# A change to a kernel

A Trainium2 kernel in raw Bass. Each change is traced through the code before it is run; then its result is given, and at the end why.

## The kernel

This version passes the check below. Parts that the changes do not touch are left out, as marked.

~~~python
from contextlib import ExitStack
import numpy as np
import concourse.bass as bass
from concourse import mybir
P = 128
F32 = mybir.dt.float32
I32 = mybir.dt.int32
U8 = mybir.dt.uint8
BF16 = mybir.dt.bfloat16
F16 = mybir.dt.float16
ALU = mybir.AluOpType
ACT = mybir.ActivationFunctionType
AX_X = mybir.AxisListType.X
EPS = 1e-5
SLOPE = 0.2
FAR = 1e30
BANK = 512
WIN = 42
U = 4
Q4 = 4
MAX_COUNT = 255.0
def build(nc, x, src, dst, edge_weight, W1, b1, Wt, bt, W2, b2, W, a, identity, below, spare, steps, out):
    N, D = x.shape
    E = src.shape[0]
    H = W1.shape[1]
    NT = (N + P - 1) // P
    REST = N - (NT - 1) * P
# ... lines 28 to 33 left out
    NC = -(-(N + WIN) // 4) * 4
    ROWS_IN = 100
    CI = ET // ROWS_IN
    W_ROW = H + 1
# ... lines 38 to 40 left out
    acc_src = [nc.dram_tensor(f"acc_src_{u}", (N + EP, W_ROW), F32, kind="Internal").ap() for u in range(U)]
    acc_dst = nc.dram_tensor("acc_dst", (N + EP, W_ROW), F32, kind="Internal").ap()
# ... lines 43 to 50 left out
    def rows(t):
        return P if t < NT - 1 else REST
    with ExitStack() as ctx:
        def sb(name, shape, dt=F32):
            return ctx.enter_context(nc.sbuf_tensor(name, shape, dt))
        def sem(name):
            return ctx.enter_context(nc.semaphore(name))
        ident = sb("ident", [P, P])
        x_sb = sb("x_sb", [P, NT, D])
        w2_sb = sb("w2_sb", [H, 2 * D])
        b2_row = sb("b2_row", [P, 2 * D])
        w_sb = sb("w_sb", [D, D])
        a_row = sb("a_row", [P, 2 * D])
        stats = sb("stats", [P, NT, 6])
        mean_var = sb("mean_var", [P, NT, 2])
        std = sb("std", [P, NT, 1])
        rstd = sb("rstd", [P, NT, 1])
        until_nodes = ctx.enter_context(ExitStack())
        accT = until_nodes.enter_context(nc.sbuf_tensor("accT", [H, NC], F32, side="right"))
        cnt_row = until_nodes.enter_context(nc.sbuf_tensor("cnt_row", [1, NC], F32, side="right"))
        until_summed = ctx.enter_context(ExitStack())
        edges = until_summed.enter_context(nc.sbuf_tensor("edges", [EP, 6, ET], F32, side="right"))
# ... lines 73 to 76 left out
        psum = [ctx.enter_context(nc.psum_tensor(f"ps{i}", [P, BANK], F32)) for i in range(8)]
# ... lines 78 to 82 left out
        std_ready = sem("std_ready")
        var_ready = sem("var_ready")
        h_ready = sem("h_ready")
# ... lines 86 to 90 left out
        class Chain:
            def __init__(self):
                self.n = 0
            def __call__(self, eng, ins):
                self.n += 1
# ... lines 96 to 102 stand in the diff
            for t in range(NT):
                last = dve.bn_aggr(mean_var[:, t, :], stats[:, t, :])
# ... lines 105 to 117 stand in the diff
            h_sb = esb("h_sb", [P, NT, D])
            w1a = esb("w1a", [D + 1, H])
            w1b = esb("w1b", [D, H])
            hT = esb("hT", [D + 1, NT, P])
            BT = 5
# ... lines 123 to 152 left out
            with nc.Block() as block:
# ... lines 154 to 201 left out
                def _(sp):
# ... lines 203 to 243 left out
                    for b in range(NT // BT):
# ... lines 245 to 250 left out
                        ):
                            lo = b * BT * P
                            whole = BT if b < NT // BT - 1 else BT - 1
                            sp.dma_start(table[lo:lo + whole * P, :].rearrange("(t p) h -> p t h", p=P),
                                         of[:, 0:whole, :]).then_inc(stored[q], 16)
                            n += 1
                            if whole < BT:
                                sp.dma_start(table[lo + whole * P:N, :], of[0:REST, whole, :]).then_inc(stored[q], 16)
                                n += 1
                        assert n == STORES or b == NT // BT - 1
                    last = (NT // BT - 1) % 2
                    for q in range(2):
                        batches = (NT // BT + 1 - q) // 2
                        sp.wait_ge(stored[q], 16 * STORES * (batches + (q == last)))
                @block.gpsimd
                def _(pool):
                    pool.memset(accT[:, :], 0.0).then_inc(zeros_set, 1)
                    pool.memset(cnt_row[:, :], 0.0)
                    pool.memset(cols[:, :, :].rearrange("p t n -> p (t n)").bitcast(I32), 0)
                @block.scalar
                def _(act):
                    act.wait_ge(var_ready, 1)
                    nc.scalar.activation(std[:, :, :], mean_var[:, :, 1:2], ACT.Sqrt).then_inc(std_ready, 1)
# ... lines 274 to 283 left out
                    for acc in acc_src:
                        for k in range(2):
                            act.dma_start(acc.rearrange("(k p c) w -> k p (c w)", k=2, p=EP)[k], accT[0:EP, 0:(N + EP) // EP // 2 * W_ROW])\
                                .then_inc(zeroed, 16)
                            n += 1
                    for k in range(3):
                        act.dma_start(q_parts[k][N:NC, :], accT[0:NC - N, 0:H // 2].bitcast(BF16))\
# ... lines 291 to 293 left out
                    act.wait_ge(zeroed, 16 * n)
                @block.vector
                def _(dve):
                    dve.memset(x_sb[:, NT - 1, :], 0.0).then_inc(tail_set, 1)
# ... lines 298 to 304 stand in the diff
                    dve.wait_ge(w_ready, 1)
                    split(dve, raw[:, 2, :], t_rest[:, :], [t_3[:, k, :] for k in range(3)]).then_inc(w_ready, 1)
                    for t in range(NT):
                        dve.wait_ge(hT_ready, t + 1)
                        dve.tensor_copy(hT[0:D, t, :], psum[t % 2][0:D, 0:P]).then_inc(hT_used, 1)
                        if t >= 1:
                            copy_pq(dve, t - 1)
                    copy_pq(dve, NT - 1)
                    place_edges(dve)
                @block.tensor
                def _(pe):
                    pe.wait_ge(loaded, 160)
                    pe.wait_ge(h_ready, 1)
                    for t in range(NT + 1):
                        if t < NT:
                            if t >= 2:
                                pe.wait_ge(hT_used, t - 1)
                            pe.transpose(psum[t % 2][0:D, 0:P], h_sb[:, t, :], ident[:, :]).then_inc(hT_ready, 1)
# ... lines 323 to 332 left out
                    for k in range(3):
                        for c in range(0, CI, U):
# ... lines 335 to 337 left out
                            for v in range(U):
                                last = pe.transpose(psum[4 + n % 4][0:EP, v * ROWS_IN:(v + 1) * ROWS_IN],
                                                    raw[:, k, (c + v) * EP:(c + v + 1) * EP],
                                                    ident[0:ROWS_IN, 0:ROWS_IN])
                            last.then_inc(turned, 1)
# ... lines 343 to 352 left out
        with ExitStack() as mid:
            def msb(name, shape, dt=F32):
                return mid.enter_context(nc.sbuf_tensor(name, shape, dt))
            def msem(name):
                return mid.enter_context(nc.semaphore(name))
# ... lines 358 to 385 left out
            AT_CNT, AT_MULT = 64, 128
            PER = -(-NT // 3)
            CHUNKS = [(b, min(PER, NT - b)) for b in range(0, NT, PER)]
            NCH = len(CHUNKS)
# ... lines 390 to 416 left out
            own = msem("own")
# ... lines 418 to 423 left out
            with nc.Block() as block:
# ... lines 425 to 493 left out
                    def step(ins, r, q, k):
                        ins.then_inc(own, 1)
                        dve.wait_ge(own, (r * Q4 + q) * OWN + k)
# ... lines 497 to 641 left out
                def _(pe):
# ... lines 643 to 675 left out
                    def count_pairs(r, q, chunks):
                        g, s = r * Q4 + q, q % 2
                        pe.wait_ge(pair_hot_ready, g + 1)
                        for c in chunks:
                            b, n = CHUNKS[c]
                            past(pe, pairs_used, g * NCH + (c - 1))
                            for u in range(U):
                                last = pe.matmul(ps_pair[(NCH * q + c) % 2][:, 0:n * WIN], src_hot[:, s, u, :],
                                                 pair_hot[:, s, u, b * WIN:(b + n) * WIN],
                                                 start=(u == 0), stop=(u == U - 1))
                            last.then_inc(pairs_ready, 1)
                    def sum_rows(r, q):
# ... lines 688 to 702 left out
                        for u in range(U):
                            last = pe.matmul(ps_dst[0:EP, AT_MULT + u:AT_MULT + u + 1], equal_b[:, s, u, :],
                                             ones[:, :], start=True, stop=True)
                        last.then_inc(summed, 1)
# ... lines 707 to 711 left out
                    def work(r):
                        for q in range(Q4):
# ... lines 714 to 717 left out
                            sum_rows(r, q)
                            if exists(r, q + 3):
                                time_part(*after(r, q + 3))
# ... lines 721 to 762 stand in the diff
            return eng.If(eng.value_load(flag_i[0:1, 0:1], min_val=0, max_val=1) == 1)
        with ExitStack() as gen:
            def gsb(name, shape, dt=F32):
                return gen.enter_context(nc.sbuf_tensor(name, shape, dt))
            def gsem(name):
                return gen.enter_context(nc.semaphore(name))
            g_zeros = gsb("g_zeros", [EP, N])
# ... lines 770 to 803 left out
            with nc.Block() as block:
                @block.sync
                def _(sp):
# ... lines 807 to 856 left out
                def _(dve):
                    with if_general(dve):
                        dve.wait_ge(g_loaded, 64)
                        OWN_G = 2 + 3 * U + 2
                        with dve.Fori(0, G) as g:
                            def step(k, ins):
                                ins.then_inc(g_own, 1)
                                dve.wait_ge(g_own, g * OWN_G + k)
# ... lines 865 to 877 left out
                            for u in range(U):
# ... lines 879 to 892 left out
                                if u == 0:
                                    dve.wait_ge(g_fetched, (g + 1) * (2 * U * 16))
                                    dve.wait_ge(g_temb_out, g + 1)
                                    dve.tensor_tensor(g_rows[:, 0, :, :], g_rows[:, 0, :, :], g_rows[:, 1, :, :],
                                                      ALU.add).then_inc(g_half, 1)
                                    dve.wait_ge(g_half, g + 1)
                                    dve.tensor_tensor(g_rows[:, 0, :, :], g_rows[:, 0, :, :], g_temb[:, :, :],
                                                      ALU.add).then_inc(g_pre, 1)
# ... lines 901 to 909 left out
                def _(act):
                    with if_general(act):
                        with act.Fori(0, G) as g:
                            act.wait_ge(g_temb_in, g + 1)
                            nc.scalar.activation(g_temb[:, :, :], g_temb[:, :, :], ACT.Silu).then_inc(g_temb_out, 1)
                            act.wait_ge(g_pre, g + 1)
                            nc.scalar.activation(g_hid[:, :, :], g_rows[:, 0, :, :], ACT.Silu).then_inc(g_hid_ready, 1)
                            act.wait_ge(g_summed, (g + 1) * U)
                            for k in range(2):
                                last = nc.scalar.copy(g_sums[:, k, :, 0:H],
                                                      psum[2 + k][0:EP, :].rearrange("p (u h) -> p u h", u=U))
                            last.then_inc(g_sums_ready, 1)
                @block.tensor
                def _(pe):
                    with if_general(pe):
                        with pe.Fori(0, G) as g:
                            pe.wait_ge(g_keys, g + 1)
                            for k in range(2):
                                for u in range(U):
                                    last = pe.transpose(psum[k][0:EP, u * EP:(u + 1) * EP],
                                                        g_key[:, k, u:u + 1].to_broadcast([EP, EP]),
                                                        ident[0:EP, 0:EP])
                            last.then_inc(g_turned, 1)
                            pe.wait_ge(g_hid_ready, g + 1)
                            for u in range(U):
                                pe.wait_ge(g_equal_ready, g * U + (u + 1))
                                for k in range(2):
                                    last = pe.matmul(psum[2 + k][0:EP, u * H:(u + 1) * H], g_equal[:, k, :],
# ... lines 938 to 1105 stand in the diff
        GROW = 1.0 / SLOPE - 1.0
# ... lines 1107 to 1112 stand in the diff
        src_grown = sb("src_grown", [P, NT])
        total = sb("total", [P, 2, 2])
        far = sb("far", [P, 1])
# ... lines 1116 to 1121 stand in the diff
        cnt_loaded = sem("cnt_loaded")
        relu_ready = sem("relu_ready")
        score_ready = sem("score_ready")
        shift_ready = sem("shift_ready")
# ... lines 1126 to 1137 left out
        CN = [(lo, min(BANK, N - lo)) for lo in range(0, N, BANK)]
        assert len(CN) <= 7
        def tiles_scalar(act, counts, general):
# ... lines 1141 to 1148 left out
            def relu(t):
# ... lines 1150 to 1152 left out
                nc.scalar.activation(weight[0:n, t % QS, :], s2_row[0:n, 0:N], ACT.Relu,
                                     bias=src_grown[0:n, t:t + 1], scale=GROW).then_inc(relu_ready, 1)
# ... lines 1155 to 1170 left out
        def tiles_vector(dve, counts, general):
            def largest(t):
# ... lines 1173 to 1175 left out
                def step(k, ins):
                    ins.then_inc(own_way, 1)
                    dve.wait_ge(own_way, t * OWN_D + k)
# ... lines 1179 to 1181 left out
                step(2, dve.tensor_tensor(z[:, 1:2], z[:, 0:1], from_src[0:n, t:t + 1], ALU.add))
                step(3, dve.scalar_tensor_tensor(z[:, 2:3], z[:, 1:2], SLOPE, z[:, 1:2], ALU.mult, ALU.max))
                dve.scalar_tensor_tensor(shift[0:n, t:t + 1], from_src[0:n, t:t + 1], SLOPE, z[:, 2:3],
                                         ALU.mult, ALU.subtract).then_inc(shift_ready, 1)
            def weigh(t):
                n, q = rows(t), t % 2
# ... lines 1188 to 1191 left out
                own_step(t, 1, dve.scalar_tensor_tensor(w, w, BOUND, counts(t), ALU.min, ALU.mult,
                                                        accum_out=total[0:n, q, 0:1]))
                own_step(t, 2, dve.tensor_scalar(total[0:n, q, 0:1], total[0:n, q, 0:1], 0.5, None, ALU.max))
                own_step(t, 3, dve.reciprocal(total[0:n, q, 1:2], total[0:n, q, 0:1]))
                dve.tensor_scalar(gain[0:n, q, :], hh[0:n, t, :], total[0:n, q, 1:2], None,
                                  ALU.mult).then_inc(gain_ready, 1)
            def own_step(t, k, ins):
                ins.then_inc(own_weigh, 1)
                dve.wait_ge(own_weigh, t * OWN_W + k)
# ... lines 1201 to 1206 stand in the diff
                weigh(t)
                if general and t + 1 < NT:
                    largest(t + 1)
        def from_bytes(t):
            return cols[0:rows(t), t, 0:N]
        def from_dram(t):
            return cnt[0:rows(t), :]
        with nc.Block() as block:
            @block.sync
            def _(sp):
                with if_general(sp):
                    for t in range(NT):
                        n = rows(t)
                        if t >= 1:
                            sp.wait_ge(gain_ready, t)
                        sp.dma_start(cnt[0:n, :],
                                     pairs[t * P * N:(t * P + n) * N, :].rearrange("(p d) o -> p (d o)", p=n))\
                            .then_inc(cnt_loaded, 16)
                    sp.wait_ge(cnt_loaded, 16 * NT)
                full = (NT - 1) * P
                sp.wait_ge(y_ready, NT)
                sp.dma_start(out[0:full, :].rearrange("(t p) d -> p t d", p=P), y[:, 0:NT - 1, :]).then_inc(written, 16)
                sp.dma_start(out[full:N, :], y[0:REST, NT - 1, :]).then_inc(written, 16)
                sp.wait_ge(written, 32)
            @block.gpsimd
            def _(pool):
                for t in range(NT):
                    n = rows(t)
                    pool.wait_ge(relu_ready, t + 1)
                    pool.tensor_tensor(weight[0:n, t % QS, :], weight[0:n, t % QS, :], s2_row[0:n, 0:N],
                                       ALU.add).then_inc(score_ready, 1)
# ... lines 1238 to 1243 stand in the diff
                    tiles_vector(dve, from_bytes, False)
                dve.wait_ge(spread, NT)
                for c, (lo, n) in enumerate(CN):
                    dve.tensor_scalar(low[:, lo:lo + n], psum[c][0:D, 0:n], 0.0, None, ALU.min).then_inc(low_ready, 1)
                for c, (lo, n) in enumerate(CN):
                    dve.wait_ge(exp_ready, c + 1)
                    chain(dve, dve.tensor_scalar(low[:, lo:lo + n], low[:, lo:lo + n], -1.0, None, ALU.add))
                    dve.scalar_tensor_tensor(act_out[:, lo:lo + n], psum[c][0:D, 0:n], 0.0, low[:, lo:lo + n],
                                             ALU.max, ALU.add).then_inc(elu_ready, 1)
                for t in range(NT):
                    n = rows(t)
                    dve.wait_ge(yT_ready, t + 1)
                    dve.tensor_tensor(y[0:n, t, :], psum[t % 2][0:n, 0:D], x1[0:n, t, :], ALU.add)\
# ... lines 1257 to 1263 stand in the diff
                    tiles_scalar(act, from_dram, True)
                with act.Else():
                    tiles_scalar(act, from_bytes, False)
                for c, (lo, n) in enumerate(CN):
                    act.wait_ge(low_ready, c + 1)
# ... lines 1269 to 1274 stand in the diff
                    for c, (lo, m) in enumerate(CN):
                        last = pe.matmul(psum[c][0:D, 0:m], gain[0:n, q, :], weight[0:n, t % QS, lo:lo + m],
                                         start=(t == 0), stop=(t == NT - 1))
                    last.then_inc(spread, 1)
                pe.wait_ge(elu_ready, len(CN))
                for t in range(NT):
                    n = rows(t)
                    if t >= 2:
                        pe.wait_ge(y_ready, t - 1)
                    pe.transpose(psum[t % 2][0:n, 0:D], act_out[:, t * P:t * P + n], ident[0:D, 0:D])\
                        .then_inc(yT_ready, 1)
INPUTS = ["x", "src", "dst", "edge_weight", "L0_gnn_W1", "L0_gnn_b1", "L0_gnn_Wt", "L0_gnn_bt", "L0_gnn_W2",
          "L0_gnn_b2", "L1_gnn_W", "L1_gnn_a"]
def constants(N, E):
    rows = max(k for k in range(1, P + 1) if E % k == 0)
    p = np.arange(rows)
# ... lines 1291 to 1296 left out
def kernel(**inputs):
# ... lines 1298 to 1300 left out
    N, D = arrays["x"].shape
# ... lines 1302 to 1311 left out
~~~

## The check

Each version is built for the chip and then run in the instruction-level simulator with its race detector on. The run must end, and the outputs must be finite and agree with the reference within bounds. A version can fail by a data race, a semaphore race, a deadlock, NaN or inf, wrong values, a read of memory that it has not written, or a refusal by the build. The simulator fills memory that was never written with NaN and refuses most reads of bytes that still belong to an earlier tile. The race detector takes semaphore waits and drains, with what follows from them, as order. Queue order serves between TensorE's matmuls and transposes, except in the row-tile case below; on another engine it does not order a compute instruction's write after an earlier compute instruction's read, whatever the distance. It also counts as data races, when nothing orders them, two engines on one PSUM bank and 32-partition quadrant, reads included; two matmuls from different row tiles of one tiling mode into one bank and quadrant; and two Pool instructions in which different Q7 cores both read or both write the same 16 partitions, the cores being counted from each operand's start partition. A wait on an engine's compute instruction covers its earlier compute instructions. Most reads of SBUF or PSUM bytes last written under another tensor's name are refused, padding included.

## Change 1, to the kernel above

~~~diff
--- before.py
+++ after.py
@@ -96,7 +96,7 @@
                 ins.then_inc(dve_step, 1)
                 eng.wait_ge(dve_step, self.n)
         chain = Chain()
-        def layer_norm(dve, step, rows_in, h_sb, which):
+        def layer_norm(dve, step, rows_in, h_sb):
             for t in range(NT):
                 last = dve.bn_stats(stats[:, t, :], rows_in[:, t, :])
             step(dve, last)
@@ -105,13 +105,12 @@
             step(dve, last)
             dve.tensor_scalar(mean_var[:, :, 1:2], mean_var[:, :, 1:2], EPS, None,
                               ALU.add).then_inc(var_ready, 1)
-            dve.wait_ge(std_ready, 1 + which)
+            dve.wait_ge(std_ready, 1)
             step(dve, dve.reciprocal(rstd[:, :, :], std[:, :, :]))
             step(dve, dve.tensor_tensor(h_sb[:, :, :], rows_in[:, :, :],
                                         mean_var[:, :, 0:1].to_broadcast([P, NT, D]), ALU.subtract))
-            step(dve, dve.tensor_tensor(h_sb[:, :, :], h_sb[:, :, :],
-                                        rstd[:, :, :].to_broadcast([P, NT, D]), ALU.mult))
-            dve.tensor_scalar(h_sb[:, :, :], h_sb[:, :, :], 0.0, None, ALU.max).then_inc(h_ready, 1)
+            dve.scalar_tensor_tensor(h_sb[:, :, :], h_sb[:, :, :], 0.0, rstd[:, :, :].to_broadcast([P, NT, D]),
+                                     ALU.max, ALU.mult).then_inc(h_ready, 1)
         with ExitStack() as early:
             def esb(name, shape, dt=F32):
                 return early.enter_context(nc.sbuf_tensor(name, shape, dt))
@@ -298,7 +297,7 @@
                     dve.memset(hT[D:D + 1, :, :], 1.0)
                     windows(dve)
                     dve.wait_ge(loaded, 160)
-                    layer_norm(dve, chain, x_sb, h_sb, 0)
+                    layer_norm(dve, chain, x_sb, h_sb)
                     dve.wait_ge(w_loaded, 32)
                     split(dve, w_f[:, :, :], t_rest[0:1, 0:2 * H].rearrange("p (a h) -> p a h", a=2),
                           [w_3[:, :, k, :] for k in range(3)]).then_inc(w_ready, 1)
@@ -721,42 +720,205 @@
                             if exists(r, q + 2):
                                 turn(*after(r, q + 2))
                     rounds(pe, work, R)
-        s_sb = sb("s_sb", [P, NT, W_ROW])
-        def load_sums(sp, tables, done):
-            full = (NT - 1) * P
-            for u in range(U):
-                sp.dma_start(tables[:, u, 0:NT - 1, :],
-                             acc_src[u][0:full, :].rearrange("(t p) w -> p t w", p=P)).then_inc(done, 16)
-                sp.dma_start(tables[0:REST, u, NT - 1, :], acc_src[u][full:N, :]).then_inc(done, 16)
-        def join_tables(dve, tables):
-            for u in range(1, U):
-                chain(dve, dve.tensor_tensor(s_sb[:, :, :], (tables[:, 0] if u == 1 else s_sb)[:, :, :],
-                                             tables[:, u, :, :], ALU.add))
+        CT = BANK // P
+        CH = [(t, min(CT, NT - t)) for t in range(0, NT, CT)]
+        x1 = sb("x1", [P, NT, D])
+        h2T = sb("h2T", [D, NT * P])
+        from_src = sb("from_src", [P, NT])
+        s2_row = sb("s2_row", [P, N])
+        cnt_src = sb("cnt_src", [P, NT])
+        class Update:
+            def __init__(self, name, stack, LS):
+                self.LS = LS
+                def usb(what, shape):
+                    return stack.enter_context(nc.sbuf_tensor(f"{what}_{name}", shape, F32))
+                def usem(what):
+                    return stack.enter_context(nc.semaphore(f"{what}_{name}"))
+                self.tables = usb("tables", [P, LS, U, CT, W_ROW])
+                self.sum_src = usb("sum_src", [P, 2, CT, H])
+                self.sT = usb("sT", [H, 2, CT * P])
+                self.normed = usb("normed", [P, 2, CT, D])
+                self.w_srcT = usb("w_srcT", [D, P + 1])
+                self.a_col = usb("a_col", [D, 2])
+                self.a_rep = usb("a_rep", [D, P])
+                self.a_loaded = usem("a_loaded")
+                self.a_ready = usem("a_ready")
+                self.v_in = usem("v_in")
+                self.v_ready = usem("v_ready")
+                self.tables_loaded = [usem(f"tables_loaded_{k}") for k in range(LS)]
+                self.joined = usem("joined")
+                self.sT_in = usem("sT_in")
+                self.sT_ready = usem("sT_ready")
+                self.up_ready = usem("up_ready")
+                self.x1_ready = usem("x1_ready")
+                self.var_ready = usem("var_ready")
+                self.std_ready = usem("std_ready")
+                self.normed_ready = usem("normed_ready")
+                self.h2T_in = usem("h2T_in")
+                self.h2T_ready = usem("h2T_ready")
+                self.s2_in = usem("s2_in")
+                self.s2_ready = usem("s2_ready")
+                self.from_ready = usem("from_ready")
+                self.own = usem("own")
+            def sync(self, sp):
+                LS = self.LS
+                for k in range(2):
+                    sp.dma_start(self.a_col[:, k:k + 1], a[0:1, k * D:(k + 1) * D].rearrange("o d -> d o"),
+                                 allow_slow_non_contiguous=True).then_inc(self.a_loaded, 16)
+                for c, (t, k) in enumerate(CH):
+                    if c >= LS:
+                        sp.wait_ge(self.joined, c - LS + 1)
+                    for u in range(U):
+                        of = acc_src[u][t * P:t * P + k * P, :] if rows(t + k - 1) == P else acc_src[u][t * P:N, :]
+                        n = P if k > 1 else rows(t)
+                        sp.dma_start(self.tables[0:n, c % LS, u, 0:k, :], of.rearrange("(t p) w -> p t w", p=n))\
+                            .then_inc(self.tables_loaded[c % LS], 16)
+            def vector(self, dve):
+                LS = self.LS
+                m = 0
+                def step(ins):
+                    nonlocal m
+                    m += 1
+                    ins.then_inc(self.own, 1)
+                    dve.wait_ge(self.own, m)
+                dve.wait_ge(self.a_loaded, 32)
+                dve.tensor_copy(self.a_rep[:, :], self.a_col[:, 1:2].to_broadcast([D, P])).then_inc(self.a_ready, 1)
+                for c, (t, k) in enumerate(CH):
+                    n = P if k > 1 else rows(t)
+                    tiles = slice(t, t + k)
+                    four = self.tables[0:n, c % LS, :, 0:k, :]
+                    s = self.sum_src[0:n, c % 2, 0:k, :]
+                    dve.wait_ge(self.tables_loaded[c % LS], (c // LS + 1) * U * 16)
+                    if c >= 2:
+                        dve.wait_ge(self.sT_in, c - 1)
+                    step(dve.tensor_tensor(four[:, 0:2], four[:, 0:2], four[:, 2:4], ALU.add))
+                    dve.tensor_tensor(s, four[:, 0, :, 0:H], four[:, 1, :, 0:H], ALU.add).then_inc(self.joined, 1)
+                    step(dve.tensor_tensor(cnt_src[0:n, tiles], four[:, 0, :, H], four[:, 1, :, H], ALU.add))
+                    of = x1[0:n, tiles, :]
+                    step(dve.tensor_tensor(of, b2_row[0:n, 0:D].unsqueeze(1).to_broadcast([n, k, D]),
+                                           cnt_src[0:n, tiles].unsqueeze(2).to_broadcast([n, k, D]), ALU.mult))
+                    step(dve.tensor_tensor(of, of, x_sb[0:n, tiles, :], ALU.add))
+                    dve.wait_ge(self.up_ready, c + 1)
+                    dve.tensor_tensor(of, of, psum[2 + c % 2][0:n, 0:k * D].rearrange("p (t d) -> p t d", t=k),
+                                      ALU.add).then_inc(self.x1_ready, 1)
+                    dve.wait_ge(self.x1_ready, c + 1)
+                    for j in range(t, t + k):
+                        last = dve.bn_stats(stats[0:n, j, :], x1[0:n, j, :])
+                    step(last)
+                    for j in range(t, t + k):
+                        last = dve.bn_aggr(mean_var[0:n, j, :], stats[0:n, j, :])
+                    step(last)
+                    dve.tensor_scalar(mean_var[0:n, tiles, 1:2], mean_var[0:n, tiles, 1:2], EPS, None,
+                                      ALU.add).then_inc(self.var_ready, 1)
+                    h = self.normed[0:n, c % 2, 0:k, :]
+                    if c >= 2:
+                        dve.wait_ge(self.h2T_in, c - 1)
+                    step(dve.tensor_tensor(h, of, mean_var[0:n, tiles, 0:1].to_broadcast([n, k, D]), ALU.subtract))
+                    dve.wait_ge(self.std_ready, c + 1)
+                    step(dve.reciprocal(rstd[0:n, tiles, :], std[0:n, tiles, :]))
+                    dve.scalar_tensor_tensor(h, h, 0.0, rstd[0:n, tiles, :].to_broadcast([n, k, D]),
+                                             ALU.max, ALU.mult).then_inc(self.normed_ready, 1)
+                dve.wait_ge(self.s2_in, len(CH))
+                dve.tensor_copy(from_src[:, 0:NT - 1], psum[7][:, 0:NT - 1])
+                dve.tensor_copy(from_src[0:REST, NT - 1:NT], psum[7][0:REST, NT - 1:NT]).then_inc(self.from_ready, 1)
+            def scalar(self, act):
+                act.wait_ge(self.v_in, 1)
+                nc.scalar.copy(self.w_srcT[:, :], psum[6][0:D, 0:P + 1]).then_inc(self.v_ready, 1)
+                for c in range(len(CH) + 1):
+                    if c < len(CH):
+                        t, k = CH[c]
+                        n = k * P if k > 1 else rows(t)
+                        act.wait_ge(self.sT_in, c + 1)
+                        if c >= 2:
+                            act.wait_ge(self.up_ready, c - 1)
+                        nc.scalar.copy(self.sT[:, c % 2, 0:n], psum[c % 2][:, 0:n]).then_inc(self.sT_ready, 1)
+                    if c >= 1:
+                        t, k = CH[c - 1]
+                        n = k * P if k > 1 else rows(t)
+                        of = slice(t * P, t * P + n)
+                        act.wait_ge(self.h2T_in, c)
+                        nc.scalar.copy(h2T[:, of], psum[4][0:D, 0:n]).then_inc(self.h2T_ready, 1)
+                        act.wait_ge(self.s2_in, c)
+                        nc.scalar.copy(s2_row[:, of], psum[5][:, 0:n]).then_inc(self.s2_ready, 1)
+                    if c < len(CH):
+                        t, k = CH[c]
+                        n = P if k > 1 else rows(t)
+                        act.wait_ge(self.var_ready, c + 1)
+                        nc.scalar.activation(std[0:n, t:t + k, :], mean_var[0:n, t:t + k, 1:2],
+                                             ACT.Sqrt).then_inc(self.std_ready, 1)
+            def tensor(self, pe):
+                pe.wait_ge(self.a_ready, 1)
+                pe.matmul(psum[6][0:D, 0:P], w_sb[:, :], self.a_rep[:, :], start=True, stop=True)
+                pe.matmul(psum[6][0:D, P:P + 1], w_sb[:, :], self.a_col[:, 0:1], start=True, stop=True)\
+                    .then_inc(self.v_in, 1)
+                for c in range(len(CH) + 1):
+                    if c < len(CH):
+                        t, k = CH[c]
+                        pe.wait_ge(self.joined, c + 1)
+                        if c >= 2:
+                            pe.wait_ge(self.sT_ready, c - 1)
+                        for j in range(k):
+                            n = rows(t + j)
+                            last = pe.transpose(psum[c % 2][:, j * P:j * P + n], self.sum_src[0:n, c % 2, j, :],
+                                                ident[0:n, 0:n])
+                        last.then_inc(self.sT_in, 1)
+                        pe.wait_ge(self.sT_ready, c + 1)
+                        if c >= 2:
+                            pe.wait_ge(self.x1_ready, c - 1)
+                        for j in range(k):
+                            n = rows(t + j)
+                            of = slice((t + j) * P, (t + j) * P + n)
+                            to = psum[2 + c % 2][0:n, j * D:(j + 1) * D]
+                            pe.matmul(to, self.sT[:, c % 2, j * P:j * P + n], w2_sb[:, 0:D], start=True, stop=False)
+                            pe.matmul(to, accT[:, of], w2_sb[:, D:2 * D], start=False, stop=False)
+                            last = pe.matmul(to, cnt_row[:, of], b2_row[0:1, D:2 * D], start=False, stop=True)
+                        last.then_inc(self.up_ready, 1)
+                    if c >= 1:
+                        t, k = CH[c - 1]
+                        pe.wait_ge(self.normed_ready, c)
+                        pe.wait_ge(self.v_ready, 1)
+                        if c >= 2:
+                            pe.wait_ge(self.h2T_ready, c - 1)
+                        for j in range(k):
+                            n = rows(t + j)
+                            last = pe.transpose(psum[4][0:D, j * P:j * P + n], self.normed[0:n, (c - 1) % 2, j, :],
+                                                ident[0:n, 0:n])
+                        last.then_inc(self.h2T_in, 1)
+                        pe.wait_ge(self.h2T_ready, c)
+                        if c >= 2:
+                            pe.wait_ge(self.s2_ready, c - 1)
+                        for j in range(k):
+                            n = rows(t + j)
+                            pe.matmul(psum[7][0:n, t + j:t + j + 1], h2T[:, (t + j) * P:(t + j) * P + n],
+                                      self.w_srcT[:, P:P + 1], start=True, stop=True)
+                        n = k * P if k > 1 else rows(t)
+                        pe.matmul(psum[5][:, 0:n], self.w_srcT[:, 0:P], h2T[:, t * P:t * P + n],
+                                  start=True, stop=True).then_inc(self.s2_in, 1)
         with ExitStack() as looking:
-            tables = looking.enter_context(nc.sbuf_tensor("tables", [P, U, NT, W_ROW], F32))
             most = looking.enter_context(nc.sbuf_tensor("most", [P, 1], F32))
-            tail_clear = looking.enter_context(nc.semaphore("tail_clear"))
-            tables_loaded = looking.enter_context(nc.semaphore("tables_loaded"))
             most_ready = looking.enter_context(nc.semaphore("most_ready"))
             most_turned = looking.enter_context(nc.semaphore("most_turned"))
+            update = Update("fast", looking, 3)
             with nc.Block() as block:
                 @block.sync
                 def _(sp):
-                    sp.wait_ge(tail_clear, 1)
-                    load_sums(sp, tables, tables_loaded)
+                    update.sync(sp)
                 @block.vector
                 def _(dve):
-                    dve.memset(tables[:, :, NT - 1, :], 0.0).then_inc(tail_clear, 1)
-                    dve.wait_ge(tables_loaded, 2 * U * 16)
-                    join_tables(dve, tables)
-                    dve.tensor_reduce(most[:, :], s_sb[:, :, H], AX_X, ALU.max).then_inc(most_ready, 1)
+                    chain(dve, dve.memset(cnt_src[:, :], 0.0))
+                    update.vector(dve)
+                    dve.tensor_reduce(most[:, :], cnt_src[:, :], AX_X, ALU.max).then_inc(most_ready, 1)
                     dve.wait_ge(most_turned, 1)
                     chain(dve, dve.tensor_reduce(flag[:, 1:2], psum[0][0:1, 0:P], AX_X, ALU.max))
                     dve.tensor_scalar(flag[:, 2:3], flag[:, 0:1], WIN - 0.5, None, ALU.is_gt)
                     chain(dve, dve.tensor_scalar(flag[:, 3:4], flag[:, 1:2], MAX_COUNT + 0.5, None, ALU.is_gt))
                     chain(dve, dve.tensor_tensor(flag_i[:, :], flag[:, 2:3], flag[:, 3:4], ALU.max))
+                @block.scalar
+                def _(act):
+                    update.scalar(act)
                 @block.tensor
                 def _(pe):
+                    update.tensor(pe)
                     pe.wait_ge(most_ready, 1)
                     pe.transpose(psum[0][0:1, 0:P], most[:, 0:1], ident[:, :]).then_inc(most_turned, 1)
         def if_general(eng):
@@ -938,168 +1100,48 @@
                                                      g_hid[:, u, :], start=True, stop=True)
                                 last.then_inc(g_summed, 1)
         with ExitStack() as turn_back:
-            tables = turn_back.enter_context(nc.sbuf_tensor("tables_2", [P, U, NT, W_ROW], F32))
             by_dst = turn_back.enter_context(nc.sbuf_tensor("by_dst", [P, NT, W_ROW], F32))
-            tail_clear_2 = turn_back.enter_context(nc.semaphore("tail_clear_2"))
-            tables_loaded_2 = turn_back.enter_context(nc.semaphore("tables_loaded_2"))
+            by_dst_loaded = turn_back.enter_context(nc.semaphore("by_dst_loaded"))
             dst_turned = turn_back.enter_context(nc.semaphore("dst_turned"))
-            joined = turn_back.enter_context(nc.semaphore("joined"))
             dst_taken = turn_back.enter_context(nc.semaphore("dst_taken"))
+            again = Update("general", turn_back, 2)
             with nc.Block() as block:
                 @block.sync
                 def _(sp):
                     with if_general(sp):
-                        sp.wait_ge(tail_clear_2, 1)
-                        load_sums(sp, tables, tables_loaded_2)
                         full = (NT - 1) * P
                         sp.dma_start(by_dst[:, 0:NT - 1, :], acc_dst[0:full, :].rearrange("(t p) w -> p t w", p=P))\
-                            .then_inc(tables_loaded_2, 16)
-                        sp.dma_start(by_dst[0:REST, NT - 1, :], acc_dst[full:N, :]).then_inc(tables_loaded_2, 16)
+                            .then_inc(by_dst_loaded, 16)
+                        sp.dma_start(by_dst[0:REST, NT - 1, :], acc_dst[full:N, :]).then_inc(by_dst_loaded, 16)
+                        again.sync(sp)
                 @block.vector
                 def _(dve):
                     with if_general(dve):
-                        dve.memset(by_dst[:, NT - 1, :], 0.0)
-                        dve.memset(tables[:, :, NT - 1, :], 0.0).then_inc(tail_clear_2, 1)
-                        dve.wait_ge(tables_loaded_2, (2 * U + 2) * 16)
-                        for u in range(1, U):
-                            dve.tensor_tensor(s_sb[:, :, :], (tables[:, 0] if u == 1 else s_sb)[:, :, :],
-                                              tables[:, u, :, :], ALU.add).then_inc(joined, 1)
-                            dve.wait_ge(joined, u)
                         for t in range(NT):
                             n = rows(t)
                             dve.wait_ge(dst_turned, t + 1)
                             dve.tensor_copy(accT[:, t * P:t * P + n], psum[t % 2][:, 0:n])
                             dve.tensor_copy(cnt_row[:, t * P:t * P + n], psum[t % 2][0:1, P:P + n])\
                                 .then_inc(dst_taken, 1)
+                        again.vector(dve)
+                @block.scalar
+                def _(act):
+                    with if_general(act):
+                        again.scalar(act)
                 @block.tensor
                 def _(pe):
                     with if_general(pe):
-                        pe.wait_ge(tables_loaded_2, (2 * U + 2) * 16)
+                        pe.wait_ge(by_dst_loaded, 32)
                         for t in range(NT):
+                            n = rows(t)
                             if t >= 2:
                                 pe.wait_ge(dst_taken, t - 1)
-                            pe.transpose(psum[t % 2][:, 0:P], by_dst[:, t, 0:H], ident[:, :])
-                            pe.transpose(psum[t % 2][0:1, P:2 * P], by_dst[:, t, H:H + 1], ident[:, :])\
+                            pe.transpose(psum[t % 2][:, 0:n], by_dst[0:n, t, 0:H], ident[0:n, 0:n])
+                            pe.transpose(psum[t % 2][0:1, P:P + n], by_dst[0:n, t, H:H + 1], ident[0:n, 0:n])\
                                 .then_inc(dst_turned, 1)
+                        pe.wait_ge(dst_taken, NT)
+                        again.tensor(pe)
         until_summed.close()
-        x1 = sb("x1", [P, NT, D])
-        hh = sb("hh", [P, NT, D])
-        from_src = sb("from_src", [P, NT])
-        nodes_summed = sem("nodes_summed")
-        sT_ready = sem("sT_ready")
-        sT_used = sem("sT_used")
-        up_ready = sem("up_ready")
-        up_used = sem("up_used")
-        NP = NT * P
-        CH = [(c, min(BANK, NP - c)) for c in range(0, NP, BANK)]
-        late = ctx.enter_context(ExitStack())
-        s2_row = sb("s2_row", [P, NP])
-        with ExitStack() as back:
-            def bsb(name, shape, dt=F32):
-                return back.enter_context(nc.sbuf_tensor(name, shape, dt))
-            h_sb = bsb("h2_sb", [P, NT, D])
-            sT = bsb("sT", [P, 2, P])
-            h2T = bsb("h2T", [D, NT, P])
-            w_src = bsb("w_src", [D, D + 1])
-            a_col = bsb("a_col", [D, 2])
-            a_rep = bsb("a_rep", [D, P])
-            v_rep = bsb("v_rep", [D, P])
-            col_loaded = sem("col_loaded")
-            rep_ready = sem("rep_ready")
-            wT_ready = sem("wT_ready")
-            wT_used = sem("wT_used")
-            h2T_ready = sem("h2T_ready")
-            h2T_used = sem("h2T_used")
-            hh_ready = sem("hh_ready")
-            hh_used = sem("hh_used")
-            s2_ready = sem("s2_ready")
-            s2_used = sem("s2_used")
-            with nc.Block() as block:
-                @block.sync
-                def _(sp):
-                    for k in range(2):
-                        sp.dma_start(a_col[:, k:k + 1], a[0:1, k * D:(k + 1) * D].rearrange("o d -> d o"),
-                                     allow_slow_non_contiguous=True).then_inc(col_loaded, 16)
-                @block.vector
-                def _(dve):
-                    chain(dve, dve.memset(x1[:, NT - 1, :], 0.0))
-                    for t in range(NT):
-                        n = rows(t)
-                        dve.wait_ge(up_ready, t + 1)
-                        dve.tensor_tensor(x1[0:n, t, :], psum[2 + t % 2][0:n, 0:D], x_sb[0:n, t, :],
-                                          ALU.add).then_inc(up_used, 1)
-                        dve.wait_ge(up_used, t + 1)
-                        last = dve.scalar_tensor_tensor(x1[0:n, t, :], b2_row[0:n, 0:D], s_sb[0:n, t, H:H + 1],
-                                                        x1[0:n, t, :], ALU.mult, ALU.add)
-                    chain(dve, last)
-                    dve.wait_ge(col_loaded, 32)
-                    dve.tensor_copy(a_rep[:, :], a_col[:, 1:2].to_broadcast([D, P])).then_inc(rep_ready, 1)
-                    layer_norm(dve, chain, x1, h_sb, 1)
-                    dve.wait_ge(wT_ready, 1)
-                    dve.tensor_copy(w_src[:, :], psum[4][0:D, 0:D + 1])
-                    dve.tensor_copy(v_rep[:, :], psum[4][0:D, P:2 * P]).then_inc(wT_used, 1)
-                    for t in range(NT):
-                        dve.wait_ge(h2T_ready, t + 1)
-                        dve.tensor_copy(h2T[:, t, :], psum[t % 2][0:D, 0:P]).then_inc(h2T_used, 1)
-                    for t in range(NT):
-                        dve.wait_ge(hh_ready, t + 1)
-                        dve.tensor_copy(hh[:, t, :], psum[2 + t % 2][:, 0:D])
-                        dve.tensor_copy(from_src[:, t:t + 1], psum[2 + t % 2][:, D:D + 1]).then_inc(hh_used, 1)
-                @block.scalar
-                def _(act):
-                    for t in range(NT):
-                        act.wait_ge(sT_ready, t + 1)
-                        if t >= 2:
-                            act.wait_ge(up_ready, t - 1)
-                        nc.scalar.copy(sT[:, t % 2, :], psum[t % 2][:, 0:P]).then_inc(sT_used, 1)
-                    act.wait_ge(var_ready, 2)
-                    nc.scalar.activation(std[:, :, :], mean_var[:, :, 1:2], ACT.Sqrt).then_inc(std_ready, 1)
-                    for c, (lo, n) in enumerate(CH):
-                        act.wait_ge(s2_ready, c + 1)
-                        nc.scalar.copy(s2_row[:, lo:lo + n], psum[6 + c % 2][:, 0:n]).then_inc(s2_used, 1)
-                @block.tensor
-                def _(pe):
-                    for t in range(NT + 1):
-                        if t < NT:
-                            if t >= 2:
-                                pe.wait_ge(sT_used, t - 1)
-                            pe.transpose(psum[t % 2][:, 0:P], s_sb[:, t, 0:H], ident[:, :]).then_inc(sT_ready, 1)
-                        if t >= 1:
-                            u = t - 1
-                            pe.wait_ge(sT_used, u + 1)
-                            if u >= 2:
-                                pe.wait_ge(up_used, u - 1)
-                            n = rows(u)
-                            of = slice(u * P, u * P + n)
-                            pe.matmul(psum[2 + u % 2][0:n, 0:D], sT[:, u % 2, 0:n], w2_sb[:, 0:D],
-                                      start=True, stop=False)
-                            pe.matmul(psum[2 + u % 2][0:n, 0:D], accT[:, of], w2_sb[:, D:2 * D],
-                                      start=False, stop=False)
-                            pe.matmul(psum[2 + u % 2][0:n, 0:D], cnt_row[:, of], b2_row[0:1, D:2 * D],
-                                      start=False, stop=True).then_inc(up_ready, 1)
-                    pe.wait_ge(rep_ready, 1)
-                    pe.transpose(psum[4][0:D, 0:D], w_sb[:, :], ident[0:D, 0:D])
-                    pe.matmul(psum[4][0:D, D:D + 1], w_sb[:, :], a_col[:, 0:1], start=True, stop=True)
-                    pe.matmul(psum[4][0:D, P:2 * P], w_sb[:, :], a_rep[:, :], start=True, stop=True)\
-                        .then_inc(wT_ready, 1)
-                    pe.wait_ge(h_ready, 2)
-                    for t in range(NT):
-                        if t >= 2:
-                            pe.wait_ge(h2T_used, t - 1)
-                        pe.transpose(psum[t % 2][0:D, 0:P], h_sb[:, t, :], ident[:, :]).then_inc(h2T_ready, 1)
-                    pe.wait_ge(wT_used, 1)
-                    pe.wait_ge(h2T_used, NT)
-                    for c, (lo, n) in enumerate(CH):
-                        if c >= 2:
-                            pe.wait_ge(s2_used, c - 1)
-                        pe.matmul(psum[6 + c % 2][:, 0:n], v_rep[:, :],
-                                  h2T[:, :, :].rearrange("d t p -> d (t p)")[:, lo:lo + n], start=True, stop=True)\
-                            .then_inc(s2_ready, 1)
-                    for t in range(NT):
-                        if t >= 2:
-                            pe.wait_ge(hh_used, t - 1)
-                        pe.matmul(psum[2 + t % 2][:, 0:D + 1], h2T[:, t, :], w_src[:, :], start=True, stop=True)\
-                            .then_inc(hh_ready, 1)
         until_nodes.close()
         QS = 4
         PS = 3
@@ -1107,6 +1149,8 @@
         BOUND = 1e30
         weight = sb("weight", [P, QS, N])
         cnt = sb("cnt", [P, N])
+        hh = sb("hh", [P, NT, D])
+        wT = sb("wT", [D, D])
         apart = sb("apart", [P, PS, N], BF16)
         best = sb("best", [P, NT, 3])
         shift = sb("shift", [P, NT])
@@ -1116,6 +1160,11 @@
         gain = sb("gain", [P, 2, D])
         low, act_out = cnt[0:D, :], weight[0:D, 1, :]
         y = weight[:, 0, 0:NT * D].rearrange("p (t d) -> p t d", t=NT)
+        HH = [(t, min(7, NT - t)) for t in range(0, NT, 7)]
+        wT_in = sem("wT_in")
+        wT_ready = sem("wT_ready")
+        hh_in = sem("hh_in")
+        hh_used = sem("hh_used")
         src_ready = sem("src_ready")
         far_set = sem("far_set")
         apart_ready = sem("apart_ready")
@@ -1201,6 +1250,17 @@
             largest(0)
             if not general:
                 largest(1)
+            for b, (t, k) in enumerate(HH):
+                n = rows(t + k - 1)
+                dve.wait_ge(hh_in, b + 1)
+                if n < P and k > 1:
+                    dve.tensor_copy(hh[:, t:t + k - 1, :],
+                                    psum[3 + b][:, 0:(k - 1) * D].rearrange("p (t d) -> p t d", d=D))
+                    dve.tensor_copy(hh[0:n, t + k - 1, :], psum[3 + b][0:n, (k - 1) * D:k * D]).then_inc(hh_used, 1)
+                else:
+                    dve.tensor_copy(hh[0:n, t:t + k, :],
+                                    psum[3 + b][0:n, 0:k * D].rearrange("p (t d) -> p t d", d=D)).then_inc(hh_used, 1)
+            dve.wait_ge(hh_used, len(HH))
             for t in range(NT):
                 if not general and t + 2 < NT:
                     largest(t + 2)
@@ -1238,6 +1298,8 @@
             @block.vector
             def _(dve):
                 dve.memset(far[:, :], FAR).then_inc(far_set, 1)
+                dve.wait_ge(wT_in, 1)
+                dve.tensor_copy(wT[:, :], psum[7][0:D, 0:D]).then_inc(wT_ready, 1)
                 with if_general(dve):
                     tiles_vector(dve, from_dram, True)
                 with dve.Else():
@@ -1257,7 +1319,8 @@
                         .then_inc(y_ready, 1)
             @block.scalar
             def _(act):
-                nc.scalar.mul(src_grown[:, :], from_src[:, :], GROW).then_inc(src_ready, 1)
+                nc.scalar.mul(src_grown[:, 0:NT - 1], from_src[:, 0:NT - 1], GROW)
+                nc.scalar.mul(src_grown[0:REST, NT - 1:NT], from_src[0:REST, NT - 1:NT], GROW).then_inc(src_ready, 1)
                 act.wait_ge(src_ready, 1)
                 act.wait_ge(far_set, 1)
                 with if_general(act):
@@ -1269,6 +1332,15 @@
                     nc.scalar.activation(low[:, lo:lo + n], low[:, lo:lo + n], ACT.Exp).then_inc(exp_ready, 1)
             @block.tensor
             def _(pe):
+                pe.transpose(psum[7][0:D, 0:D], w_sb[:, :], ident[0:D, 0:D]).then_inc(wT_in, 1)
+                pe.wait_ge(wT_ready, 1)
+                for b, (t, k) in enumerate(HH):
+                    for j in range(k):
+                        n = rows(t + j)
+                        last = pe.matmul(psum[3 + b][0:n, j * D:(j + 1) * D], h2T[:, (t + j) * P:(t + j) * P + n],
+                                         wT[:, :], start=True, stop=True)
+                    last.then_inc(hh_in, 1)
+                pe.wait_ge(hh_used, len(HH))
                 for t in range(NT):
                     n, q = rows(t), t % 2
                     pe.wait_ge(gain_ready, t + 1)
~~~

### Trace

1. Hunks in order.
 - `layer_norm` loses `which`. Multiply then max becomes one `scalar_tensor_tensor` (max 0, then times `rstd`).
 - Its call changes to match.
 - `s_sb`, `load_sums` and `join_tables` go. `x1`, `h2T`, `from_src`, `s2_row`, `cnt_src` and class `Update` arrive, with a `tables` ring of LS slots, banks 0-7 except as shared, and semaphores such as `joined`, `sT_in`, `up_ready`, `own`.
 - `looking` runs `Update("fast", looking, 3)`, `turn_back` runs `Update("general", turn_back, 2)`.
 - The old node block goes.
 - The last stage gains `hh`, `wT`, `HH`, banks 3-6 for hh and bank 7 for wT.
 - `src_grown` is written in two pieces.

2. Layer norm. `rstd` is positive, so max(h,0)*rstd equals max(h*rstd,0). The subtract goes through `step` first, so the fused op reads landed data. The only act wait is `std_ready` 1, and act increments it once. The values hold.

3. Sizes. The store loop works in batches of BT = 5, with the last batch ending in the REST rows, so NT is a multiple of 5. `assert len(CN) <= 7` keeps N at or below 3584, so NT is at most 28. In `Update.sync` a last chunk with k > 1 and REST < 128 would need `(t p)` with p=128 to divide N - tP. With a partial last tile it must therefore be alone, NT % 4 == 1, which gives NT 5 or 25. N itself comes from `x.shape`, whose value is not printed. Rings of 3 and 2 slots and four HH groups in banks 3 to 6 point to NT = 25. Then CH has 7 chunks: (0,4), (4,4), ..., (20,4), (24,1).

4. Loads. For c = 0, 1, 2 sync issues four DMAs each into slots 0, 1, 2 with no wait. Each slot has its own semaphore, and vector waits `(c // LS + 1) * U * 16`: 64 for c = 0, 128 for c = 3, 192 for c = 6. Slot 0's next DMAs are issued only after a `joined` wait that follows the 64, so those counts cannot mix. For c = 6, k = 1 and n = REST, so only REST rows are loaded and `four` reads only 0:n.

5. Does the `joined` wait cover every reader of a slot? Vector, chunk 0, in order:
 - `step(dve.tensor_tensor(four[:, 0:2], four[:, 0:2], four[:, 2:4], ALU.add))`
 - `dve.tensor_tensor(s, four[:, 0, :, 0:H], four[:, 1, :, 0:H], ALU.add).then_inc(self.joined, 1)`
 - `step(dve.tensor_tensor(cnt_src[0:n, tiles], four[:, 0, :, H], four[:, 1, :, H], ALU.add))`
 The third reads column H of tables u = 0 and u = 1 in slot 0, and it is issued after the instruction that increments `joined`.
 Sync at c = 3 runs `sp.wait_ge(self.joined, c - LS + 1)`, i.e. `joined >= 1`, then writes `self.tables[0:n, c % LS, u, 0:k, :]`, slot 0, all W_ROW columns, column H included. The increment fires when the second instruction completes. That covers it and what came before it, not the third. The third increments `own`, which only vector waits on.
 Between the DVE read of `four[:, 0, :, H]` and the DMA write of the same bytes there is thus no order.

6. Could another path order them? Sync waits on nothing else in this loop. The slot's load semaphore orders DMA to vector, the other direction. For c = 4, `joined >= 2` implies chunk 1's s-sum, which is after chunk 0's count read, but slot 1 is then being overwritten against chunk 1's own count read. The same gap exists at c = 3, 4, 5 and 6. DMA latency would often hide it in time, but the detector takes waits and drains as order, not time. The general update with LS = 2 has it from c = 2. Only NT = 5 (two chunks) would leave the gap unused.

7. PSUM and deadlock in `Update`. PE at c = 0: joined 1, transposes to bank 0, `sT_in` 1; act copies, `sT_ready` 1; matmuls into bank 2, `up_ready` 1. Vector adds and gives `x1_ready` 1, then var, std, normed. PE at c = 1 first does chunk 1 and then waits `normed_ready` 1. Vector reaches joined 2 after normed 1, with std 1 given by act at the end of its iteration 0. At c = 6 vector waits `sT_in` 5 and `h2T_in` 5, both for chunk 4. At c = 7 PE finishes chunk 6 alone. No cycle appears. Banks 0/1 are guarded by `sT_ready`, 2/3 by `x1_ready`, 4 by `h2T_ready`, 5 by `s2_ready`. Bank 7 is read only after `s2_in` reaches 7.

8. Accumulation groups. In bank 2 + c % 2 each j runs start, middle, stop before the next j starts, so the clearing of bits over the bank (the Trainium skill's PSUM page) finds no open group. All operands begin at partition 0, so there is no row-tile clash.

9. Unwritten bytes. `cnt_src` is memset over all rows before `most` reduces it. `from_src` and `src_grown` are taken as full tiles plus 0:REST. `hh` in group 3 (21,4) copies three full tiles and then 0:n. `a_col` is covered for PE by `a_ready`. The last h2T columns past N are neither written nor read.

10. Last stage. PE fills banks 3-6, vector copies after `hh_in`, and PE waits `hh_used` 4 before the spread matmuls over banks 0-6. `wT` is read after `wT_ready`. `largest(0)` and `largest(1)` need only act's first tiles, as far as the printed lines show, so no hang appears. Exact SBUF totals depend on left-out shapes such as that of `cols`, so none is formed. `looking` swaps 25-tile tables (51600 bytes) and `s_sb` (12900) for a 3-slot ring (24768) plus about 43 KB of others, a growth of a few KB.

11. `turn_back`. Transposes use 0:n rows, and `dst_taken` NT precedes `again.tensor`, so accT and banks 0/1 are settled. The ring fault of step 5 repeats there.

12. Weighing. The ring overwrite in `looking` is missing its order on every schedule and every input, since this block runs unconditionally. It is met at chunk 3 against chunk 0's count read. Less likely are a space refusal, which unseen shapes would decide, and a small NT at which no slot is reused. The forecast is a data race on `tables` between the sync queue's DMA and the vector read of column H.

Verdict before the run: it fails with a data race (chance of passing: 6 in 100).

### Result

The version failed with a data race.

~~~text
RaceCondition: Single-core race (core 0)
WRITE(tables_fast) without proper synchronization with prior op READ(tables_fast) which is DVE instruction #5364, but this WRITE is only synchronized with DVE instructions through #5363. The current op is SDMA packets on HWDGE queue of SP (qSPDynamicHW) engines 0,1,2,3,4,5,6,7,8,9,10,11,12,13,14,15 (#872 on engine 0).
Prior Instruction I-3453 : DVE TensorTensor out=[dt.float32@cnt_src_set:[[25, 128], [1, 4]]] in=[dt.float32@tables_fast_set+128:[[6192, 128], [129, 4]], dt.float32@tables_fast_set+644:[[6192, 128], [129, 4]]] op=AluOpType.add  update:S[own_fast]++1
Current Instruction I-3424 :  SP DMACopy wait:S[joined_fast]>=1 out=[dt.float32@tables_fast_set:[[6192, 128], [129, 4], [1, 129]]] in=[dt.float32@acc_src_0_set+198144:[[129, 128], [16512, 4], [1, 129]]] queue=qSPDynamicHW mode=Copy oob_is_err=True cce_op=AluOpType.bypass single_packet=False ant_dge_precooked=True  update:S[tables_loaded_0_fast]+=16
~~~

## Trying a fix

Step 5 found this: DVE instruction #5364, I-3453, reads column H of `tables_fast` (offset 128), while `joined_fast` >= 1 orders the SP load I-3424 only after DVE #5363. The increment must cover both reads; step 11 rightly extends the fault to the general update, which shares this method.

~~~diff
--- before.py
+++ after.py
@@ -793,6 +793,6 @@
                         dve.wait_ge(self.sT_in, c - 1)
                     step(dve.tensor_tensor(four[:, 0:2], four[:, 0:2], four[:, 2:4], ALU.add))
+                    step(dve.tensor_tensor(cnt_src[0:n, tiles], four[:, 0, :, H], four[:, 1, :, H], ALU.add))
                     dve.tensor_tensor(s, four[:, 0, :, 0:H], four[:, 1, :, 0:H], ALU.add).then_inc(self.joined, 1)
-                    step(dve.tensor_tensor(cnt_src[0:n, tiles], four[:, 0, :, H], four[:, 1, :, H], ALU.add))
                     of = x1[0:n, tiles, :]
                     step(dve.tensor_tensor(of, b2_row[0:n, 0:D].unsqueeze(1).to_broadcast([n, k, D]),
~~~

With the count sum first, `joined` follows the last read of the slot, so sync's wait covers every reader; `step` still lands `cnt_src` before its use, and the tensor engine's wait still covers `sum_src`. No semaphore count, buffer or wait is added, and no cycle appears. The remaining risk is a second fault that this race hid, likely in the rewritten last stage, some lines of which are left out. Chance of passing: 84 in 100.

The patched version passed the check.

The run confirms that the race on the ring slots is gone and that the check found no second fault behind it; the patched version was not run on a chip. The patch cures the fault and keeps the whole change. In return, `joined`, and with it the tensor engine's start on `sum_src`, now follows the count sum and its `own` wait. The printed text does not show whether any run took the general branch, so that side rests on the shared method. The forecast's remark about the last stage was a guess at left-out lines.

## Why change 1 failed

The rule comes from the check: a wait on an engine's compute instruction covers that instruction and its earlier compute instructions, not later ones. Before the change no such order was needed, because each update loaded its whole table once and no slot was ever refilled.

On a chip no semaphore orders the pair either. The read is four elements per partition, and the Trainium skill's page on DMA gives about 0.6 µs to HWDGE's first byte, so the read probably wins. Nothing guarantees it, and a loss would corrupt counts. Not run.

The trace in hindsight. Step 5 decided it, and step 6 ruled out another ordering path. The slot waits 64, 128 and 192, the 24768-byte ring and the chunk list recount correctly. The message settles NT = 25 (`cnt_src` row of 25), which step 3 inferred from the ring sizes, and H = 128, so the doubt about a small NT is gone. Step 10 left the SBUF total open because shapes such as that of `cols` are left out; the program was built and ran, and the patched version passed. The same gap in the general update, named in steps 6 and 11, is not reported by this message; the patched version closes it too, since both share the class.

To carry over. When whole-tensor loads become a slot ring released by a semaphore, list every read of the slot, on every engine that reads it, and check that the refill's waits follow each of them: through an increment on that engine's last read or on a later compute instruction of it, or through another semaphore that follows the read. A small read of one extra column counts as much as the main sum.
